# Reordering loads, the pairwise-term spread, the V transform and the A rounds across the five engine streams of the hand-synchronised CIN kernel

A Trainium2 kernel in raw Bass, reviewed for correctness before it was run.

## The reference

~~~python
import numpy as np
import jax
import jax.numpy as jnp
def _softmax(x, axis=-1):
    return jax.nn.softmax(x, axis=axis)
def _gelu(x):
    return jax.nn.gelu(x, approximate=True)
def _silu(x):
    return jax.nn.silu(x)
def _sigmoid(x):
    return jax.nn.sigmoid(x)
def _layernorm(x, axis=-1, eps=1e-05):
    m = jnp.mean(x, axis=axis, keepdims=True)
    v = jnp.var(x, axis=axis, keepdims=True)
    return (x - m) / jnp.sqrt(v + eps)
def _scatter_add(tgt, idx, src, axis=0):
    return tgt.at[idx].add(src)
def _segment_sum(src, seg, n):
    return jax.ops.segment_sum(src, seg, n)
kernel_name = 'mk_rec_standalone_d1_rec_r8_3d0e9f'
def setup_inputs(seed: int=0):
    np.random.seed(seed)
    _w = jnp.asarray
    def _rec_inputs():
        import jax
        import jax.numpy as jnp
        _rk = jax.random.key(seed)
        r_inputs = -0.000520686 + 1.00062 * jax.random.normal(jax.random.fold_in(_rk, 1), (512, 256), jnp.float32)
        return r_inputs
    r_inputs = _rec_inputs()
    def _L0_rec_setup():
        import jax, jax.numpy as jnp
        import numpy as np
        NUM_FIELDS = 32
        EMBED_DIM = 64
        CIN_UNITS = [128, 128, 128]
        BATCH = 1024
        key = jax.random.key(seed)
        ks = jax.random.split(key, 9)
        inputs = jax.random.normal(ks[0], (BATCH, NUM_FIELDS * EMBED_DIM), dtype=jnp.float32)
        W1 = jax.random.normal(ks[1], (CIN_UNITS[0], NUM_FIELDS * NUM_FIELDS), dtype=jnp.float32) * 0.02
        b1 = jax.random.normal(ks[2], (CIN_UNITS[0],), dtype=jnp.float32) * 0.02
        W2 = jax.random.normal(ks[3], (CIN_UNITS[1], NUM_FIELDS * CIN_UNITS[0]), dtype=jnp.float32) * 0.02
        b2 = jax.random.normal(ks[4], (CIN_UNITS[1],), dtype=jnp.float32) * 0.02
        W3 = jax.random.normal(ks[5], (CIN_UNITS[2], NUM_FIELDS * CIN_UNITS[1]), dtype=jnp.float32) * 0.02
        b3 = jax.random.normal(ks[6], (CIN_UNITS[2],), dtype=jnp.float32) * 0.02
        fc_W = jax.random.normal(ks[7], (1, sum(CIN_UNITS)), dtype=jnp.float32) * 0.02
        fc_b = jax.random.normal(ks[8], (1,), dtype=jnp.float32) * 0.02
        return {'inputs': inputs, 'W1': W1, 'b1': b1, 'W2': W2, 'b2': b2, 'W3': W3, 'b3': b3, 'fc_W': fc_W, 'fc_b': fc_b}
    _L0_rec_all = _L0_rec_setup()
    _L0_rec_in = {k: v for k, v in _L0_rec_all.items() if k in ('W1', 'b1', 'W2', 'b2', 'W3', 'b3', 'fc_W', 'fc_b')}
    del _L0_rec_all
    return {'r_inputs': r_inputs, 'L0_rec_W1': _L0_rec_in['W1'], 'L0_rec_b1': _L0_rec_in['b1'], 'L0_rec_W2': _L0_rec_in['W2'], 'L0_rec_b2': _L0_rec_in['b2'], 'L0_rec_W3': _L0_rec_in['W3'], 'L0_rec_b3': _L0_rec_in['b3'], 'L0_rec_fc_W': _L0_rec_in['fc_W'], 'L0_rec_fc_b': _L0_rec_in['fc_b']}
def reference(r_inputs, L0_rec_W1, L0_rec_b1, L0_rec_W2, L0_rec_b2, L0_rec_W3, L0_rec_b3, L0_rec_fc_W, L0_rec_fc_b):
    import jax
    import jax.numpy as jnp
    def _L0_rec_ref(inputs, W1, b1, W2, b2, W3, b3, fc_W, fc_b):
        import jax, jax.numpy as jnp
        import numpy as np
        NUM_FIELDS = 32
        EMBED_DIM = 64
        CIN_UNITS = [128, 128, 128]
        BATCH = 1024
        X0 = inputs.reshape(-1, NUM_FIELDS, EMBED_DIM)
        Xi = X0
        pools = []
        for W, b in ((W1, b1), (W2, b2), (W3, b3)):
            out_ch = W.shape[0]
            m = Xi.shape[1]
            Wr = W.reshape(out_ch, NUM_FIELDS, m)
            Xi = jnp.einsum('bhd,bmd,ohm->bod', X0, Xi, Wr) + b[None, :, None]
            pools.append(Xi.sum(axis=-1))
        concat = jnp.concatenate(pools, axis=-1)
        return concat @ fc_W.T + fc_b
    y = _L0_rec_ref(r_inputs, L0_rec_W1, L0_rec_b1, L0_rec_W2, L0_rec_b2, L0_rec_W3, L0_rec_b3, L0_rec_fc_W, L0_rec_fc_b)
    return y
_drawn_inputs = setup_inputs
def setup_inputs(seed=0):
    import zlib
    import numpy as np
    out = dict(_drawn_inputs(seed))
    spreads = {}
    factors = {}
    for name, (base, spread) in spreads.items():
        noise = np.random.default_rng([zlib.crc32(name.encode()), seed]).standard_normal(out[name].shape)
        drawn = base * np.exp(spread * noise) if base else spread * noise
        out[name] = jnp.asarray(drawn.astype(out[name].dtype))
    for name, factor in factors.items():
        out[name] = (out[name] * factor).astype(out[name].dtype)
    return out
~~~

## The kernel before

This version passed the check below.

~~~python
from contextlib import ExitStack
import concourse.bass as bass
from concourse import mybir
P = 128
B = 64
H = 32
D = 64
M = 128
COLS = B * D
N = 512
CHUNKS = COLS // N
J = 4
TILES = 4
HALF = H // 2
HALVES = 2
PER_HALF = TILES // HALVES
PAIRED = 4
EVEN, LIN = TILES, TILES + 2
W_PARTS, A_PARTS = TILES + 2, TILES + 3
TERM_HI, TERM_LO, TERM_HI2, TERMS = 0, 32, 64, 96
PICKED = 6
X_BUFS = 4
ROUNDS, FIELDS = 4, 4
EXT = H + HALF
FC2_COL = EXT - 1
V_COLS = 64
def cin_kernel(nc, x, xl, xr, w1, w2, w3, vecs, fc_b, out):
    f32 = mybir.dt.float32
    f32r = mybir.dt.float32r
    ALU = mybir.AluOpType
    ACT = mybir.ActivationFunctionType
    AX = mybir.AxisListType
    scratch = nc.dram_tensor("a_by_fields", (EXT * EXT, M), f32, kind="Internal").ap()
    ctx = ExitStack()
    with ctx:
        def sb(name, shape, dt=f32):
            return ctx.enter_context(nc.sbuf_tensor(name, shape, dt))
        def pb(name, shape):
            return ctx.enter_context(nc.psum_tensor(name, shape, f32))
        def sem(name):
            return ctx.enter_context(nc.semaphore(name))
        early = ExitStack()
        def early_sb(name, shape, dt=f32):
            return early.enter_context(nc.sbuf_tensor(name, shape, dt))
        per_chunk = 2 * TILES * N
        early_sb("features_of_chunks_0_to_3", [P, 4 * per_chunk])
        w3_sb = early_sb("w3_sb", [P, H, M])
        w2_sb = early_sb("w2_sb", [P, H * M])
        w1_sb = early_sb("w1_sb", [P, 2, W_PARTS, M])
        f1 = early_sb("f1", [P, A_PARTS, M])
        f2 = early_sb("f2", [P, W_PARTS, M])
        ident = early_sb("ident", [P, P])
        spread = early_sb("spread", [P, PAIRED, P], f32r)
        vt_sb = early_sb("vt_sb", [P, M])
        early_sb("rest_of_chunk_6", [P, per_chunk - (3 * W_PARTS + A_PARTS + 2 + PAIRED) * M])
        x16 = early_sb("x16", [P, 2, N])
        z16_hi = early_sb("z16_hi", [P, N], f32r)
        z16_lo = early_sb("z16_lo", [P, N], f32r)
        at_sb = early_sb("at_sb", [P, ROUNDS, N])
        early.close()
        blank = at_sb[:, 1, :].bitcast(mybir.dt.bfloat16)
        feat = sb("feat", [P, CHUNKS, 2, TILES, N], f32r)
        x1 = sb("x1", [P, CHUNKS, N])
        xs = sb("xs", [P, CHUNKS, N], f32r)
        zz = sb("zz", [TERMS, PAIRED, N], f32r)
        x_in = sb("x_in", [P, X_BUFS, N])
        r_in = sb("r_in", [P, 2, TILES, N])
        w1_hi = sb("w1_hi", [P, W_PARTS, M], f32r)
        w1_lo = sb("w1_lo", [P, TILES, M], f32r)
        a_hi = sb("a_hi", [P, A_PARTS, M], f32r)
        a_lo = sb("a_lo", [P, TILES, M], f32r)
        pick32 = sb("pick32", [P, EXT])
        pick = sb("pick", [P, TILES, P], f32r)
        window = sb("window", [P, 2 * H - 1])
        v_st = sb("v_st", [P, V_COLS])
        v_rep = sb("v_rep", [P, H, 4])
        vec = sb("vec", [P, 6])
        b23 = sb("b23", [P, 2])
        q_sb = sb("q_sb", [P, 1])
        ones = sb("ones", [P, 1])
        xsum = sb("xsum", [P, B])
        total = sb("total", [P, B])
        y_sb = sb("y_sb", [1, B])
        fcb_sb = sb("fcb_sb", [1, 1])
        z_ps = pb("z_ps", [P, 2, PER_HALF, N])
        x1_ps = [pb("x1_ps0", [P, N]), pb("x1_ps1", [P, N])]
        a_ps = pb("a_ps", [P, 2, N])
        vt_ps = a_ps[:, 0, 0:M]
        v_ps = a_ps[:, 1, 0:P]
        q_ps = a_ps[:, 1, N - 1:N]
        y_ps = x1_ps[0][0:1, 0:B]
        x_here = [sem(f"x_here{i}") for i in range(X_BUFS)]
        r_here = [sem(f"r_here{i}") for i in range(2)]
        vec_in, w1_in, x16_in, xp_in = sem("vec_in"), sem("w1_in"), sem("x16_in"), sem("xp_in")
        w3_in = [sem(f"w3_in{i}") for i in range(4)]
        w2_in = [sem(f"w2_in{i}") for i in range(ROUNDS)]
        zz_ready, zz_saved, w1_rest_in, out_done = sem("zz_ready"), sem("zz_saved"), sem("w1_rest_in"), sem("out_done")
        a_out, f_main_in, f_rest_in = sem("a_out"), sem("f_main_in"), sem("f_rest_in")
        xs_hi, xs_lo, picked = sem("xs_hi"), sem("xs_lo"), sem("picked")
        z_done, hi_done = sem("z_done"), sem("hi_done")
        lo_done = [sem("lo_done_a"), sem("lo_done_b")]
        z16_done, hi16_done, lo16_done, xsum_done = sem("z16_done"), sem("hi16_done"), sem("lo16_done"), sem("xsum_done")
        pick32_done, pick_done = sem("pick32_done"), sem("pick_done")
        ident_done, ones_done, window_done = sem("ident_done"), sem("ones_done"), sem("window_done")
        spread_done, blank_done = sem("spread_done"), sem("blank_done")
        zeros_done, fcb_in = sem("zeros_done"), sem("fcb_in")
        fc2_done, b23_done = sem("fc2_done"), sem("b23_done")
        w_sum, w_hi_done, w_lo_done = sem("w_sum"), sem("w_hi_done"), sem("w_lo_done")
        w_rest_sum = sem("w_rest_sum")
        f_sum, a_hi_done, a_lo_done = sem("f_sum"), sem("a_hi_done"), sem("a_lo_done")
        vt_ready, vt_saved, v_ready, v_saved = sem("vt_ready"), sem("vt_saved"), sem("v_ready"), sem("v_saved")
        q_ready, q_saved, a_ready, a_saved = sem("q_ready"), sem("q_saved"), sem("a_ready"), sem("a_saved")
        x1_ready, x1_saved = sem("x1_ready"), sem("x1_saved")
        b_ready, prod_done, acc_done = sem("b_ready"), sem("prod_done"), sem("acc_done")
        last_done = sem("last_done")
        total_done, y_ready, y_done = sem("total_done"), sem("y_ready"), sem("y_done")
        ZEROS, A_OUT, F_MAIN, F_REST = 4, 16 * 12, 16 * 2 * J, 16 * 5
        def of_half(half):
            return slice(half * PER_HALF, (half + 1) * PER_HALF)
        def count(c, half):
            return HALVES * c + half + 1
        def features_free(engine, c):
            if c == 4:
                engine.wait_ge(vt_ready, 1)
            if c == 5:
                engine.wait_ge(a_ready, ROUNDS)
            if c == 6:
                engine.wait_ge(a_lo_done, 2)
                engine.wait_ge(w_lo_done, 2)
                engine.wait_ge(v_ready, 1)
                engine.wait_ge(zz_ready, 2)
            if c == 7:
                engine.wait_ge(xsum_done, 4)
                engine.wait_ge(a_out, A_OUT)
        def field_bank(c, half):
            return z_ps[:, (c + half) % 2, :, :]
        def z_of(c, half):
            if half == 0:
                return field_bank(c, 0)
            if c < PICKED:
                return r_in[:, 1, of_half(c % 2), :]
            return r_in[:, c % 2, of_half(1), :]
        block = ctx.enter_context(nc.Block())
        @block.sync
        def _(sp):
            def load_x(c):
                if c >= X_BUFS:
                    sp.wait_ge(z_done, count(c - X_BUFS, 1))
                    sp.wait_ge(xs_lo, c - X_BUFS + 1)
                sp.dma_start(x_in[:, c % X_BUFS, :], xl[:, c * N:(c + 1) * N]).then_inc(x_here[c % X_BUFS], 16)
            def load_right(c):
                if c % 2 == 0:
                    sp.wait_ge(spread_done, 3)
                else:
                    sp.wait_ge(hi_done, count(PICKED - 1, 1))
                    sp.wait_ge(lo_done[1], PICKED)
                sp.dma_start(r_in[:, c % 2, :, :], xr[c]).then_inc(r_here[c % 2], 16)
            def load_w3(i):
                part = slice(i * 2 * M, (i + 1) * 2 * M)
                sp.dma_start(w3_sb[:, :, :].rearrange("q (g i) o -> q g (i o)", g=4)[:, :, part],
                             w3.rearrange("q (g io) -> q g io", g=4)[:, :, part]).then_inc(w3_in[i], 16)
            def load_w2(t):
                part = slice(t * N, (t + 1) * N)
                sp.dma_start(w2_sb[:, :].rearrange("o (g n) -> o g n", g=2)[:, :, part],
                             w2.rearrange("o (g n) -> o g n", g=2)[:, :, part]).then_inc(w2_in[t], 16)
            def store_a(rows, g, t, left):
                sp.dma_start(bass.AP(scratch.tensor, (left + FIELDS * t) * M, [[EXT * M, rows], [1, FIELDS * M]]),
                             at_sb[64 * g:64 * g + rows, t, :]).then_inc(a_out, 16)
            load_x(0)
            sp.dma_start(w1_sb[:, :, 0:TILES, :], w1[:, :, 0:TILES, :]).then_inc(w1_in, 16)
            load_x(1)
            load_w3(0)
            load_w3(1)
            load_x(2)
            load_w3(2)
            load_w3(3)
            load_x(3)
            load_w2(0)
            load_w2(1)
            load_x(4)
            load_w2(2)
            load_w2(3)
            sp.dma_start(w1_sb[:, :, EVEN:, :], w1[:, :, EVEN:, :]).then_inc(w1_rest_in, 16)
            load_x(5)
            load_x(6)
            for t in range(ROUNDS):
                sp.wait_ge(a_saved, t + 1)
                store_a(EXT, 0, t, 0)
                store_a(EXT, 1, t, HALF)
                store_a(H, 0, t, H)
            sp.wait_ge(zeros_done, ZEROS)
            sp.wait_ge(a_out, A_OUT)
            for j in range(J):
                sp.dma_start(f1[H * j:H * j + H, 0:TILES, :], bass.AP(
                    scratch.tensor, EXT * TILES * j * M, [[(EXT + 1) * M, H], [EXT * M, TILES], [1, M]])).then_inc(f_main_in, 16)
            for e in range(2):
                for f, first in ((f1, HALF * EXT), (f2, HALF)):
                    sp.dma_start(f[e:TERMS:2, EVEN + e, :], bass.AP(
                        scratch.tensor, first * M, [[0, 3], [(EXT + 1) * M, HALF], [1, M]])).then_inc(f_rest_in, 16)
            sp.dma_start(f1[0:TERMS, LIN, :], bass.AP(
                scratch.tensor, FC2_COL * EXT * M, [[0, 3], [M, H], [1, M]])).then_inc(f_rest_in, 16)
            load_right(PICKED)
            sp.wait_ge(lo16_done, 1)
            sp.dma_start(x16[:, :, :].rearrange("p g n -> p (g n)"),
                         x.rearrange("h (c n) -> (h c) n", c=4)).then_inc(xp_in, 16)
            load_x(7)
            load_right(PICKED + 1)
            sp.dma_start(fcb_sb[:, :], fc_b).then_inc(fcb_in, 16)
            sp.wait_ge(y_done, 1)
            sp.dma_start(out, y_sb[:, :]).then_inc(out_done, 16)
            sp.wait_ge(out_done, 16)
        @block.gpsimd
        def _(pool):
            def split_x(c):
                pool.wait_ge(x_here[c % X_BUFS], 16 * (c // X_BUFS + 1))
                pool.wait_ge(xs_hi, c + 1)
                rows = slice(TERM_LO, TERM_LO + H)
                nc.gpsimd.tensor_tensor(xs[rows, c, :], x_in[rows, c % X_BUFS, :], xs[rows, c, :].bitcast(f32),
                                        ALU.subtract).then_inc(xs_lo, 1)
            def lo(c):
                features_free(pool, c)
                pool.wait_ge(hi_done, count(c, 1))
                nc.gpsimd.tensor_tensor(feat[:, c, 1, of_half(1), :], z_of(c, 1),
                                        feat[:, c, 0, of_half(1), :].bitcast(f32), ALU.subtract).then_inc(lo_done[1], 1)
            def gather(c):
                pool.wait_ge(prod_done, c + 1)
                if c > 1:
                    pool.wait_ge(acc_done, c - 1)
                nc.gpsimd.tensor_tensor(x1[:, 0, :], x1[:, 0, :], x1[:, c, :], ALU.add).then_inc(acc_done, 1)
            nc.gpsimd.memset(pick32[:, :], 0.0).then_inc(pick32_done, 1)
            for i, base in enumerate((0, H, -H)):
                pool.wait_ge(pick32_done, i + 1)
                nc.gpsimd.affine_select(out=pick32[0:2 * H, :], in_=pick32[0:2 * H, :], compare_op=ALU.not_equal,
                                        fill=1.0, base=base, pattern=[[-1, EXT]],
                                        channel_multiplier=1).then_inc(pick32_done, 1)
            nc.gpsimd.memset(r_in[:, 0, 0, :], 0.0).then_inc(spread_done, 1)
            nc.gpsimd.memset(window[:, :], 0.0).then_inc(zeros_done, 1)
            nc.gpsimd.memset(v_st[:, :], 0.0).then_inc(zeros_done, 1)
            nc.gpsimd.memset(f1[:, EVEN:LIN, :], 0.0).then_inc(zeros_done, 1)
            nc.gpsimd.memset(f2[:, :, :], 0.0).then_inc(zeros_done, 1)
            nc.gpsimd.memset(ones[:, :], 1.0).then_inc(ones_done, 1)
            nc.gpsimd.memset(ident[:, :], 0.0).then_inc(ident_done, 1)
            pool.wait_ge(ident_done, 1)
            nc.gpsimd.affine_select(out=ident[:, :], in_=ident[:, :], compare_op=ALU.not_equal, fill=1.0,
                                    base=0, pattern=[[-1, P]], channel_multiplier=1).then_inc(ident_done, 1)
            pool.wait_ge(spread_done, 1)
            spread32 = r_in[:, 0, 0, :].rearrange("p (t i h) -> p t i h", t=PAIRED, i=4)
            twice = spread32[:, :, 0:3:2, :]
            nc.gpsimd.affine_select(out=twice, in_=twice, compare_op=ALU.not_equal, fill=1.0, base=0,
                                    pattern=[[-1, PAIRED], [0, 2], [-PAIRED, H]],
                                    channel_multiplier=1).then_inc(spread_done, 1)
            pool.wait_ge(spread_done, 2)
            nc.gpsimd.tensor_copy(spread[:, :, :].rearrange("p t c -> p (t c)"), r_in[:, 0, 0, :]).then_inc(spread_done, 1)
            pool.wait_ge(vec_in, 16)
            pool.wait_ge(zeros_done, 2)
            nc.gpsimd.tensor_copy(window[:, H - 1:H], vec[:, 5:6]).then_inc(window_done, 1)
            nc.gpsimd.tensor_copy(v_st[:, FC2_COL:FC2_COL + 1], vec[:, 4:5]).then_inc(fc2_done, 1)
            nc.gpsimd.tensor_scalar(b23[:, :], vec[:, 1:3], float(D), 0.0, ALU.mult, ALU.add).then_inc(b23_done, 1)
            pool.wait_ge(w1_in, 16)
            nc.gpsimd.tensor_tensor(w1_sb[:, 0, 0:TILES, :], w1_sb[:, 0, 0:TILES, :], w1_sb[:, 1, 0:TILES, :],
                                    ALU.add).then_inc(w_sum, 1)
            pool.wait_ge(hi16_done, 1)
            pool.wait_ge(w_sum, 1)
            nc.gpsimd.tensor_tensor(z16_lo[:, :], x16[:, 0, :], z16_hi[:, :].bitcast(f32),
                                    ALU.subtract).then_inc(lo16_done, 1)
            pool.wait_ge(lo16_done, 1)
            pool.wait_ge(xs_lo, 1)
            split_x(1)
            pool.wait_ge(xs_lo, 2)
            split_x(2)
            pool.wait_ge(xs_lo, 3)
            lo(0)
            pool.wait_ge(lo_done[1], 1)
            split_x(3)
            pool.wait_ge(xs_lo, 4)
            lo(1)
            pool.wait_ge(lo_done[1], 2)
            split_x(4)
            pool.wait_ge(xs_lo, 5)
            lo(2)
            pool.wait_ge(lo_done[1], 3)
            split_x(5)
            pool.wait_ge(xs_lo, 6)
            lo(3)
            lo(4)
            lo(5)
            pool.wait_ge(lo_done[1], 6)
            split_x(6)
            pool.wait_ge(xp_in, 16)
            pool.wait_ge(xs_lo, 7)
            xp = x16[:, :, :].rearrange("p g (d b) -> p (g d) b", b=B)
            left, steps = D // 8, 0
            while left:
                if steps:
                    pool.wait_ge(xsum_done, steps)
                dst = xp[:, 0:left, :] if left > 1 else xsum[:, :].rearrange("p (n b) -> p n b", n=1)
                nc.gpsimd.tensor_tensor(dst, xp[:, 0:left, :], xp[:, left:2 * left, :],
                                        ALU.add).then_inc(xsum_done, 1)
                left, steps = left // 2, steps + 1
            lo(6)
            pool.wait_ge(xsum_done, 4)
            pool.wait_ge(lo_done[1], 7)
            split_x(7)
            pool.wait_ge(xs_lo, CHUNKS)
            lo(7)
            for c in range(1, CHUNKS - 1):
                gather(c)
        @block.scalar
        def _(act):
            def copy(dst, src):
                return nc.scalar.activation(dst, src, ACT.Copy)
            def split_x(c):
                act.wait_ge(x_here[c % X_BUFS], 16 * (c // X_BUFS + 1))
                copy(xs[:, c, :], x_in[:, c % X_BUFS, :]).then_inc(xs_hi, 1)
            def hi(c, half):
                if half == 0:
                    features_free(act, c)
                act.wait_ge(z_done, count(c, half))
                copy(feat[:, c, 0, of_half(half), :], z_of(c, half)).then_inc(hi_done, 1)
            def save_x1(c):
                act.wait_ge(x1_ready, c + 1)
                nc.scalar.activation(x1[:, c, :], x1_ps[c % 2][:, :], ACT.Identity,
                                     bias=vec[:, 0:1]).then_inc(x1_saved, 1)
            def save_a(t):
                act.wait_ge(a_ready, t + 1)
                copy(at_sb[:, t, :], a_ps[:, t % 2, :]).then_inc(a_saved, 1)
            def save_zz(i):
                act.wait_ge(zz_ready, i + 1)
                copy(zz[:, 2 * i:2 * i + 2, :], a_ps[0:TERMS, :, :]).then_inc(zz_saved, 1)
            act.dma_start(x16[:, :, :], bass.AP(x.tensor, 0, [[N, P], [HALF * COLS, 2], [1, N]])).then_inc(x16_in, 16)
            act.dma_start(vec[:, :], vecs).then_inc(vec_in, 16)
            act.wait_ge(pick32_done, 4)
            shifted = bass.AP(pick32[:, :].tensor, 0, [list(pick32[:, :].ap[0]), [1, TILES], [TILES, J], [1, H]])
            copy(pick[:, :, :].rearrange("p k (j h) -> p k j h", j=J), shifted).then_inc(pick_done, 1)
            split_x(0)
            act.wait_ge(z16_done, 1)
            copy(z16_hi[:, :], x16[:, 0, :]).then_inc(hi16_done, 1)
            split_x(1)
            act.wait_ge(w_sum, 1)
            copy(w1_hi[:, 0:TILES, :], w1_sb[:, 0, 0:TILES, :]).then_inc(w_hi_done, 1)
            hi(0, 0)
            hi(0, 1)
            save_zz(0)
            split_x(2)
            hi(1, 0)
            hi(1, 1)
            split_x(3)
            act.wait_ge(vt_ready, 1)
            copy(vt_sb[:, :], vt_ps).then_inc(vt_saved, 1)
            act.wait_ge(v_ready, 1)
            act.wait_ge(zeros_done, 2)
            v_by_field = v_ps.rearrange("o (g c) -> o g c", g=4)[:, :, 0:8]
            copy(v_st[:, 0:H].rearrange("o (g c) -> o g c", g=4), v_by_field).then_inc(v_saved, 1)
            copy(v_st[:, H:H + 8], v_by_field[:, 0, :]).then_inc(v_saved, 1)
            copy(v_st[:, H + 8:H + 15], v_by_field[:, 1, 0:7]).then_inc(v_saved, 1)
            hi(2, 0)
            split_x(4)
            hi(2, 1)
            save_a(0)
            save_a(1)
            hi(3, 0)
            act.wait_ge(w_rest_sum, 1)
            copy(w1_hi[:, EVEN:, :], w1_sb[:, 0, EVEN:, :]).then_inc(w_hi_done, 1)
            split_x(5)
            save_a(2)
            save_a(3)
            hi(3, 1)
            hi(4, 0)
            act.wait_ge(vec_in, 16)
            save_x1(0)
            hi(4, 1)
            save_x1(1)
            save_zz(1)
            act.wait_ge(zeros_done, ZEROS)
            act.wait_ge(a_out, A_OUT)
            for j in range(J):
                k = 1 if j == 0 else 0
                act.dma_start(f2[H * j:H * j + H, k:TILES, :], bass.AP(
                    scratch.tensor, (TILES * j + k) * M, [[(EXT + 1) * M, H], [1, (TILES - k) * M]])).then_inc(f_main_in, 16)
            hi(5, 0)
            hi(5, 1)
            act.wait_ge(v_saved, 1)
            copy(v_rep[:, :, :], v_st[:, 0:H].rearrange("o (h r) -> o h r", r=1).to_broadcast(
                [P, H, 4])).then_inc(v_saved, 1)
            save_x1(2)
            act.wait_ge(f_sum, 1)
            copy(a_hi[:, 0:TILES, :], f1[:, 0:TILES, :]).then_inc(a_hi_done, 1)
            save_x1(3)
            act.wait_ge(f_sum, 2)
            copy(a_hi[0:TERMS, TILES:, :], f1[0:TERMS, TILES:, :]).then_inc(a_hi_done, 1)
            split_x(6)
            save_x1(4)
            act.wait_ge(q_ready, 1)
            copy(q_sb[:, :], q_ps).then_inc(q_saved, 1)
            hi(6, 0)
            hi(6, 1)
            split_x(7)
            hi(7, 0)
            hi(7, 1)
            save_x1(5)
            save_x1(6)
            save_x1(7)
        @block.vector
        def _(dve):
            def mult(c, half):
                tiles = of_half(half)
                dve.wait_ge(x_here[c % X_BUFS], 16 * (c // X_BUFS + 1))
                if c < PICKED:
                    dve.wait_ge(picked, count(c, half))
                    right = field_bank(c, half)
                    if half == 1 and c >= 2:
                        dve.wait_ge(hi_done, count(c - 2, 1))
                        dve.wait_ge(lo_done[1], c - 1)
                else:
                    dve.wait_ge(r_here[c % 2], 16)
                    right = r_in[:, c % 2, tiles, :]
                    if half == 0:
                        dve.wait_ge(z_done, count(c - 1, 1))
                        dve.wait_ge(lo_done[0], c - 1)
                left = x_in[:, c % X_BUFS, :].rearrange("p (k n) -> p k n", k=1).to_broadcast([P, PER_HALF, N])
                nc.vector.tensor_tensor(z_of(c, half), left, right, ALU.mult).then_inc(z_done, 1)
            def lo(c):
                features_free(dve, c)
                dve.wait_ge(z_done, count(c, 0))
                dve.wait_ge(hi_done, count(c, 0))
                nc.vector.tensor_tensor(feat[:, c, 1, of_half(0), :], z_of(c, 0),
                                        feat[:, c, 0, of_half(0), :].bitcast(f32), ALU.subtract).then_inc(lo_done[0], 1)
            def chunk(c):
                mult(c, 0)
                mult(c, 1)
                lo(c)
            def main_lo(whole, main_hi, main_lo, done):
                nc.vector.tensor_tensor(main_lo[:, :, :], whole[:, 0:TILES, :], main_hi[:, 0:TILES, :].bitcast(f32),
                                        ALU.subtract).then_inc(done, 1)
            def rest_lo(whole, main_hi, done):
                rows = slice(TERM_HI2, TERMS)
                nc.vector.tensor_tensor(main_hi[rows, EVEN:, :], whole[rows, EVEN:, :],
                                        main_hi[rows, EVEN:, :].bitcast(f32), ALU.subtract).then_inc(done, 1)
            def rest_sum():
                dve.wait_ge(w1_rest_in, 16)
                nc.vector.tensor_tensor(w1_sb[:, 0, EVEN:, :], w1_sb[:, 0, EVEN:, :], w1_sb[:, 1, EVEN:, :],
                                        ALU.add).then_inc(w_rest_sum, 1)
            def product(c):
                dve.wait_ge(x1_saved, c + 1)
                dve.wait_ge(b_ready, c + 1)
                nc.vector.scalar_tensor_tensor(out=x1[:, c, :], in0=a_ps[:, c % 2, :], scalar=vec[:, 3:4],
                                               in1=x1[:, c, :], op0=ALU.add, op1=ALU.mult).then_inc(prod_done, 1)
            nc.vector.memset(blank[:, 0:N], 0.0).then_inc(blank_done, 1)
            dve.wait_ge(x_here[0], 16)
            dve.wait_ge(xs_hi, 1)
            rows = slice(TERM_LO, TERM_LO + H)
            nc.vector.tensor_tensor(xs[rows, 0, :], x_in[rows, 0, :], xs[rows, 0, :].bitcast(f32),
                                    ALU.subtract).then_inc(xs_lo, 1)
            dve.wait_ge(x16_in, 16)
            nc.vector.tensor_tensor(x16[:, 0, :], x16[:, 0, :], x16[:, 1, :], ALU.mult).then_inc(z16_done, 1)
            mult(0, 0)
            mult(0, 1)
            lo(0)
            dve.wait_ge(w_hi_done, 1)
            main_lo(w1_sb[:, 0, :, :], w1_hi, w1_lo, w_lo_done)
            chunk(1)
            chunk(2)
            mult(3, 0)
            rest_sum()
            mult(3, 1)
            lo(3)
            dve.wait_ge(w_hi_done, 2)
            rest_lo(w1_sb[:, 0, :, :], w1_hi, w_lo_done)
            chunk(4)
            chunk(5)
            dve.wait_ge(f_main_in, F_MAIN)
            nc.vector.tensor_tensor(f1[:, 0:TILES, :], f1[:, 0:TILES, :], f2[:, 0:TILES, :], ALU.add).then_inc(f_sum, 1)
            dve.wait_ge(f_rest_in, F_REST)
            nc.vector.tensor_tensor(f1[0:TERMS, EVEN:LIN, :], f1[0:TERMS, EVEN:LIN, :], f2[0:TERMS, EVEN:, :],
                                    ALU.add).then_inc(f_sum, 1)
            dve.wait_ge(f_sum, 1)
            dve.wait_ge(a_hi_done, 1)
            main_lo(f1, a_hi, a_lo, a_lo_done)
            dve.wait_ge(f_sum, 2)
            dve.wait_ge(a_hi_done, 2)
            rest_lo(f1, a_hi, a_lo_done)
            chunk(6)
            product(0)
            product(1)
            chunk(7)
            for c in range(2, CHUNKS - 1):
                product(c)
            dve.wait_ge(acc_done, CHUNKS - 2)
            nc.vector.tensor_reduce(total[:, :], x1[:, 0, :].rearrange("p (d b) -> p b d", b=B),
                                    axis=AX.X, op=ALU.add).then_inc(total_done, 1)
            dve.wait_ge(x1_saved, CHUNKS)
            dve.wait_ge(b_ready, CHUNKS)
            for half in range(HALVES):
                cols = slice(half * N // 2, (half + 1) * N // 2)
                nc.vector.scalar_tensor_tensor(out=x1[:, CHUNKS - 1, cols], in0=a_ps[:, (CHUNKS - 1) % 2, cols],
                                               scalar=vec[:, 3:4], in1=x1[:, CHUNKS - 1, cols], op0=ALU.add,
                                               op1=ALU.mult).then_inc(last_done, 1)
            dve.wait_ge(y_ready, 1)
            dve.wait_ge(fcb_in, 16)
            nc.vector.tensor_scalar(y_sb[:, :], y_ps, fcb_sb[:, 0:1], 0.0, ALU.add, ALU.add).then_inc(y_done, 1)
        @block.tensor
        def _(pe):
            def keep_clock(times):
                for _ in range(times):
                    nc.tensor.matmul(x1_ps[1][:, :], blank[:, 0:M], blank[:, 0:N], start=True, stop=True)
            def pick_right(c, half):
                pe.wait_ge(xs_lo, c + 1)
                if c >= 1 and half == 0:
                    pe.wait_ge(z_done, count(c - 1, 1))
                if c >= 1 and half == 1:
                    pe.wait_ge(lo_done[0], c)
                for k in range(PER_HALF):
                    last = nc.tensor.matmul(field_bank(c, half)[:, k, :], pick[:, half * PER_HALF + k, :], xs[:, c, :],
                                            start=True, stop=True)
                last.then_inc(picked, 1)
            def terms(bank, c, half, weights, part, start=False):
                for k in range(half * PER_HALF, (half + 1) * PER_HALF):
                    nc.tensor.matmul(bank, weights[:, k, :], feat[:, c, part, k, :],
                                     start=(start and k == 0), stop=False)
            def x1_main(c, half):
                if c >= 2 and half == 0:
                    pe.wait_ge(x1_saved, c - 1)
                pe.wait_ge(w_hi_done, 1)
                pe.wait_ge(hi_done, count(c, half))
                terms(x1_ps[c % 2][:, :], c, half, w1_hi, 0, start=(half == 0))
            def x1_low_weights(c, half):
                pe.wait_ge(hi_done, count(c, half))
                pe.wait_ge(w_lo_done, 1)
                terms(x1_ps[c % 2][:, :], c, half, w1_lo, 0)
            def x1_hi(c, half):
                x1_main(c, half)
                x1_low_weights(c, half)
            def x1_lo(c, half):
                pe.wait_ge(lo_done[half], c + 1)
                terms(x1_ps[c % 2][:, :], c, half, w1_hi, 1)
            def x1_tail(c):
                pe.wait_ge(zz_saved, c % PAIRED // 2 + 1)
                pe.wait_ge(w_hi_done, 2)
                pe.wait_ge(w_lo_done, 2)
                nc.tensor.matmul(x1_ps[c % 2][:, :], w1_hi[0:TERMS, EVEN + c // PAIRED, :], zz[:, c % PAIRED, :],
                                 start=False, stop=True).then_inc(x1_ready, 1)
            def x1_product(c):
                for half in range(HALVES):
                    x1_hi(c, half)
                    x1_lo(c, half)
                x1_tail(c)
            def a_product(c):
                bank = a_ps[:, c % 2, :]
                if c >= 2:
                    pe.wait_ge(prod_done, c - 1)
                if c == 1:
                    pe.wait_ge(q_saved, 1)
                pe.wait_ge(a_hi_done, 1)
                for half in range(HALVES):
                    pe.wait_ge(hi_done, count(c, half))
                    pe.wait_ge(lo_done[half], c + 1)
                    terms(bank, c, half, a_hi, 0, start=(half == 0))
                    terms(bank, c, half, a_hi, 1)
                pe.wait_ge(a_lo_done, 1)
                for half in range(HALVES):
                    terms(bank, c, half, a_lo, 0)
                pe.wait_ge(xs_lo, c + 1)
                pe.wait_ge(a_lo_done, 2)
                nc.tensor.matmul(bank, a_hi[0:TERMS, LIN, :], xs[0:TERMS, c, :], start=False, stop=False)
                nc.tensor.matmul(bank, a_hi[0:TERMS, EVEN + c // PAIRED, :], zz[:, c % PAIRED, :],
                                 start=False, stop=True).then_inc(b_ready, 1)
            def v_part(n):
                if n == 0:
                    pe.wait_ge(window_done, 1)
                    pe.wait_ge(zz_saved, 1)
                pe.wait_ge(w3_in[n], 16)
                for i in range(2 * n, 2 * n + 2):
                    for g in range(4):
                        last = nc.tensor.matmul(vt_ps[32 * g:32 * g + 32, :], window[:, H - 1 - i:2 * H - 1 - i],
                                                w3_sb[:, 8 * g + i, :], start=(i == 0), stop=(i == 7))
                if n == 3:
                    last.then_inc(vt_ready, 1)
            def spread16(i):
                if i == 0:
                    pe.wait_ge(spread_done, 3)
                    pe.wait_ge(lo16_done, 1)
                else:
                    pe.wait_ge(a_saved, ROUNDS)
                for t in range(2):
                    rows = a_ps[0:TERMS, t, :]
                    nc.tensor.matmul(rows, spread[:, 2 * i + t, 0:TERMS], z16_hi[:, :], start=True, stop=False)
                    last = nc.tensor.matmul(rows, spread[:, 2 * i + t, H:H + TERMS], z16_lo[:, :], start=False, stop=True)
                last.then_inc(zz_ready, 1)
            def a_round(t):
                pe.wait_ge(w2_in[t], 16)
                if t == 0:
                    pe.wait_ge(v_saved, 3)
                    pe.wait_ge(fc2_done, 1)
                if t >= 2:
                    pe.wait_ge(a_saved, t - 1)
                for g in range(2):
                    first = HALF * M * g + N * t
                    last = nc.tensor.matmul(a_ps[64 * g:64 * g + 64, t % 2, :], v_st[:, :],
                                            w2_sb[:, first:first + N], start=True, stop=True)
                last.then_inc(a_ready, 1)
            pe.wait_ge(blank_done, 1)
            keep_clock(11)
            pe.wait_ge(pick_done, 1)
            pick_right(0, 0)
            pick_right(0, 1)
            keep_clock(6)
            spread16(0)
            x1_main(0, 0)
            pick_right(1, 0)
            pick_right(1, 1)
            x1_main(0, 1)
            x1_lo(0, 0)
            x1_low_weights(0, 0)
            x1_low_weights(0, 1)
            v_part(0)
            v_part(1)
            v_part(2)
            pick_right(2, 0)
            pick_right(2, 1)
            v_part(3)
            pe.wait_ge(ident_done, 2)
            pe.wait_ge(vt_saved, 1)
            nc.tensor.transpose(v_ps, vt_sb[:, :], ident[:, :]).then_inc(v_ready, 1)
            x1_lo(0, 1)
            pick_right(3, 0)
            a_round(0)
            a_round(1)
            x1_hi(1, 0)
            pick_right(3, 1)
            a_round(2)
            a_round(3)
            pick_right(4, 0)
            x1_lo(1, 0)
            pick_right(4, 1)
            x1_hi(1, 1)
            x1_lo(1, 1)
            x1_tail(0)
            x1_tail(1)
            spread16(1)
            pick_right(5, 0)
            x1_hi(2, 0)
            x1_lo(2, 0)
            pick_right(5, 1)
            x1_hi(2, 1)
            x1_lo(2, 1)
            x1_tail(2)
            x1_product(3)
            x1_product(4)
            pe.wait_ge(v_saved, 4)
            pe.wait_ge(zz_saved, 2)
            nc.tensor.matmul(q_ps, v_rep[:, :, :].rearrange("p h r -> p (h r)"), vec[:, 1:2],
                             start=True, stop=True).then_inc(q_ready, 1)
            a_product(0)
            a_product(1)
            x1_product(5)
            a_product(2)
            x1_product(6)
            a_product(3)
            x1_product(7)
            for c in range(4, CHUNKS - 1):
                a_product(c)
            pe.wait_ge(x1_saved, CHUNKS - 1)
            pe.wait_ge(b23_done, 1)
            pe.wait_ge(xsum_done, 4)
            for i in range(2):
                fc = bass.AP(vec[:, :].tensor, 4 + i, [list(vec[:, :].ap[0]), [0, B]])
                nc.tensor.matmul(y_ps, b23[:, i:i + 1], fc, start=(i == 0), stop=False)
            nc.tensor.matmul(y_ps, q_sb[:, :], xsum[:, :], start=False, stop=False)
            a_product(CHUNKS - 1)
            pe.wait_ge(ones_done, 1)
            pe.wait_ge(total_done, 1)
            nc.tensor.matmul(y_ps, ones[:, :], total[:, :], start=False, stop=False)
            for d in range(N // B):
                if d % (N // B // HALVES) == 0:
                    pe.wait_ge(last_done, d // (N // B // HALVES) + 1)
                last = nc.tensor.matmul(y_ps, ones[:, :], x1[:, CHUNKS - 1, d * B:(d + 1) * B],
                                        start=False, stop=(d == N // B - 1))
            last.then_inc(y_ready, 1)
def fields():
    left = [[h for j in range(J) for h in range(H)] for k in range(TILES)]
    right = [[(h + TILES * j + k) % H for j in range(J) for h in range(H)] for k in range(TILES)]
    for e in range(2):
        rows = [p // 2 % HALF if p < TERMS and p % 2 == e else None for p in range(P)]
        left.append(rows)
        right.append([None if h is None else h + HALF for h in rows])
    return left, right
def kernel(**inputs):
    import numpy as np
    import concourse.bacc as bacc
    from concourse import mybir as _mybir
    from concourse.bass_utils import run_bass_kernel_spmd
    x = np.ascontiguousarray(np.asarray(inputs["r_inputs"]).reshape(B, H, D).transpose(1, 2, 0).reshape(H, COLS))
    left, right = fields()
    w1_in = np.asarray(inputs["L0_rec_W1"]).reshape(M, H, H)
    w1 = np.zeros((P, 2, W_PARTS, M), np.float32)
    for k in range(W_PARTS):
        for p in range(P):
            if left[k][p] is not None:
                w1[p, 0, k] = w1_in[:, left[k][p], right[k][p]]
                if left[k][p] != right[k][p]:
                    w1[p, 1, k] = w1_in[:, right[k][p], left[k][p]]
    vectors = [inputs["L0_rec_b1"], inputs["L0_rec_b2"], inputs["L0_rec_b3"]]
    vectors += list(np.asarray(inputs["L0_rec_fc_W"]).reshape(3, M))
    arrays = {
        "x": x,
        "xl": np.ascontiguousarray(x[left[0]]),
        "xr": np.ascontiguousarray(x[np.array(right[:TILES])].reshape(TILES, P, CHUNKS, N).transpose(2, 1, 0, 3)),
        "w1": w1,
        "w2": np.ascontiguousarray(inputs["L0_rec_W2"]),
        "w3": np.ascontiguousarray(inputs["L0_rec_W3"]),
        "vecs": np.ascontiguousarray(np.stack([np.asarray(v) for v in vectors], axis=1)),
        "fc_b": np.ascontiguousarray(np.asarray(inputs["L0_rec_fc_b"]).reshape(1, 1)),
    }
    nc = bacc.Bacc("TRN2", target_bir_lowering=False, num_devices=1)
    args = [nc.dram_tensor(n, a.shape, _mybir.dt.from_np(a.dtype), kind="ExternalInput").ap()
            for n, a in arrays.items()]
    args.append(nc.dram_tensor("y", (1, B), _mybir.dt.float32, kind="ExternalOutput").ap())
    cin_kernel(nc, *args)
    r = run_bass_kernel_spmd(nc, [arrays], core_ids=[0])
    return r.results[0]["y"].reshape(B, 1)
~~~

## The change

The change reorders the startup and middle of the kernel so that the main chunk pipeline gets going sooner. The x16 load moves to the SP queue behind the first x loads, z16 and its high/low split move later, and `spread16(0)` moves behind the V transform, so `a_ps` is used in the order vt, v, spread, A rounds. The waits on `a_ps` are swapped to match: `spread16(0)` waits for `v_saved`, and `a_round(0)` waits for `zz_saved`. `x1_product(5)` and `x1_product(6)` are also issued earlier, the first so that PE has work while the A features are prepared.

~~~diff
--- before.py
+++ after.py
@@ -169,19 +169,20 @@
             load_x(0)
             sp.dma_start(w1_sb[:, :, 0:TILES, :], w1[:, :, 0:TILES, :]).then_inc(w1_in, 16)
             load_x(1)
             load_w3(0)
+            load_x(2)
             load_w3(1)
-            load_x(2)
+            sp.dma_start(x16[:, :, :], bass.AP(x.tensor, 0, [[N, P], [HALF * COLS, 2], [1, N]])).then_inc(x16_in, 16)
+            load_x(3)
             load_w3(2)
             load_w3(3)
-            load_x(3)
+            sp.dma_start(w1_sb[:, :, EVEN:, :], w1[:, :, EVEN:, :]).then_inc(w1_rest_in, 16)
             load_w2(0)
+            load_x(4)
             load_w2(1)
-            load_x(4)
             load_w2(2)
             load_w2(3)
-            sp.dma_start(w1_sb[:, :, EVEN:, :], w1[:, :, EVEN:, :]).then_inc(w1_rest_in, 16)
             load_x(5)
             load_x(6)
             for t in range(ROUNDS):
                 sp.wait_ge(a_saved, t + 1)
@@ -238,44 +239,43 @@
             nc.gpsimd.memset(v_st[:, :], 0.0).then_inc(zeros_done, 1)
             nc.gpsimd.memset(f1[:, EVEN:LIN, :], 0.0).then_inc(zeros_done, 1)
             nc.gpsimd.memset(f2[:, :, :], 0.0).then_inc(zeros_done, 1)
             nc.gpsimd.memset(ones[:, :], 1.0).then_inc(ones_done, 1)
-            nc.gpsimd.memset(ident[:, :], 0.0).then_inc(ident_done, 1)
-            pool.wait_ge(ident_done, 1)
-            nc.gpsimd.affine_select(out=ident[:, :], in_=ident[:, :], compare_op=ALU.not_equal, fill=1.0,
-                                    base=0, pattern=[[-1, P]], channel_multiplier=1).then_inc(ident_done, 1)
             pool.wait_ge(spread_done, 1)
             spread32 = r_in[:, 0, 0, :].rearrange("p (t i h) -> p t i h", t=PAIRED, i=4)
             twice = spread32[:, :, 0:3:2, :]
             nc.gpsimd.affine_select(out=twice, in_=twice, compare_op=ALU.not_equal, fill=1.0, base=0,
                                     pattern=[[-1, PAIRED], [0, 2], [-PAIRED, H]],
                                     channel_multiplier=1).then_inc(spread_done, 1)
             pool.wait_ge(spread_done, 2)
             nc.gpsimd.tensor_copy(spread[:, :, :].rearrange("p t c -> p (t c)"), r_in[:, 0, 0, :]).then_inc(spread_done, 1)
+            pool.wait_ge(w1_in, 16)
+            nc.gpsimd.tensor_tensor(w1_sb[:, 0, 0:TILES, :], w1_sb[:, 0, 0:TILES, :], w1_sb[:, 1, 0:TILES, :],
+                                    ALU.add).then_inc(w_sum, 1)
+            pool.wait_ge(w_sum, 1)
+            pool.wait_ge(xs_lo, 1)
+            split_x(1)
+            pool.wait_ge(xs_lo, 2)
             pool.wait_ge(vec_in, 16)
             pool.wait_ge(zeros_done, 2)
             nc.gpsimd.tensor_copy(window[:, H - 1:H], vec[:, 5:6]).then_inc(window_done, 1)
             nc.gpsimd.tensor_copy(v_st[:, FC2_COL:FC2_COL + 1], vec[:, 4:5]).then_inc(fc2_done, 1)
-            nc.gpsimd.tensor_scalar(b23[:, :], vec[:, 1:3], float(D), 0.0, ALU.mult, ALU.add).then_inc(b23_done, 1)
-            pool.wait_ge(w1_in, 16)
-            nc.gpsimd.tensor_tensor(w1_sb[:, 0, 0:TILES, :], w1_sb[:, 0, 0:TILES, :], w1_sb[:, 1, 0:TILES, :],
-                                    ALU.add).then_inc(w_sum, 1)
-            pool.wait_ge(hi16_done, 1)
-            pool.wait_ge(w_sum, 1)
-            nc.gpsimd.tensor_tensor(z16_lo[:, :], x16[:, 0, :], z16_hi[:, :].bitcast(f32),
-                                    ALU.subtract).then_inc(lo16_done, 1)
-            pool.wait_ge(lo16_done, 1)
-            pool.wait_ge(xs_lo, 1)
-            split_x(1)
-            pool.wait_ge(xs_lo, 2)
+            nc.gpsimd.memset(ident[:, :], 0.0).then_inc(ident_done, 1)
+            pool.wait_ge(ident_done, 1)
+            nc.gpsimd.affine_select(out=ident[:, :], in_=ident[:, :], compare_op=ALU.not_equal, fill=1.0,
+                                    base=0, pattern=[[-1, P]], channel_multiplier=1).then_inc(ident_done, 1)
+            lo(0)
+            pool.wait_ge(lo_done[1], 1)
             split_x(2)
             pool.wait_ge(xs_lo, 3)
-            lo(0)
-            pool.wait_ge(lo_done[1], 1)
             split_x(3)
             pool.wait_ge(xs_lo, 4)
             lo(1)
             pool.wait_ge(lo_done[1], 2)
+            pool.wait_ge(hi16_done, 1)
+            nc.gpsimd.tensor_tensor(z16_lo[:, :], x16[:, 0, :], z16_hi[:, :].bitcast(f32),
+                                    ALU.subtract).then_inc(lo16_done, 1)
+            pool.wait_ge(lo16_done, 1)
             split_x(4)
             pool.wait_ge(xs_lo, 5)
             lo(2)
             pool.wait_ge(lo_done[1], 3)
@@ -285,10 +285,11 @@
             lo(4)
             lo(5)
             pool.wait_ge(lo_done[1], 6)
             split_x(6)
+            pool.wait_ge(xs_lo, 7)
+            nc.gpsimd.tensor_scalar(b23[:, :], vec[:, 1:3], float(D), 0.0, ALU.mult, ALU.add).then_inc(b23_done, 1)
             pool.wait_ge(xp_in, 16)
-            pool.wait_ge(xs_lo, 7)
             xp = x16[:, :, :].rearrange("p g (d b) -> p (g d) b", b=B)
             left, steps = D // 8, 0
             while left:
                 if steps:
@@ -326,50 +327,49 @@
                 copy(at_sb[:, t, :], a_ps[:, t % 2, :]).then_inc(a_saved, 1)
             def save_zz(i):
                 act.wait_ge(zz_ready, i + 1)
                 copy(zz[:, 2 * i:2 * i + 2, :], a_ps[0:TERMS, :, :]).then_inc(zz_saved, 1)
-            act.dma_start(x16[:, :, :], bass.AP(x.tensor, 0, [[N, P], [HALF * COLS, 2], [1, N]])).then_inc(x16_in, 16)
             act.dma_start(vec[:, :], vecs).then_inc(vec_in, 16)
             act.wait_ge(pick32_done, 4)
             shifted = bass.AP(pick32[:, :].tensor, 0, [list(pick32[:, :].ap[0]), [1, TILES], [TILES, J], [1, H]])
             copy(pick[:, :, :].rearrange("p k (j h) -> p k j h", j=J), shifted).then_inc(pick_done, 1)
             split_x(0)
-            act.wait_ge(z16_done, 1)
-            copy(z16_hi[:, :], x16[:, 0, :]).then_inc(hi16_done, 1)
             split_x(1)
             act.wait_ge(w_sum, 1)
             copy(w1_hi[:, 0:TILES, :], w1_sb[:, 0, 0:TILES, :]).then_inc(w_hi_done, 1)
             hi(0, 0)
             hi(0, 1)
-            save_zz(0)
             split_x(2)
             hi(1, 0)
+            split_x(3)
             hi(1, 1)
-            split_x(3)
+            act.wait_ge(z16_done, 1)
+            copy(z16_hi[:, :], x16[:, 0, :]).then_inc(hi16_done, 1)
             act.wait_ge(vt_ready, 1)
             copy(vt_sb[:, :], vt_ps).then_inc(vt_saved, 1)
+            hi(2, 0)
+            split_x(4)
+            hi(2, 1)
             act.wait_ge(v_ready, 1)
             act.wait_ge(zeros_done, 2)
             v_by_field = v_ps.rearrange("o (g c) -> o g c", g=4)[:, :, 0:8]
             copy(v_st[:, 0:H].rearrange("o (g c) -> o g c", g=4), v_by_field).then_inc(v_saved, 1)
             copy(v_st[:, H:H + 8], v_by_field[:, 0, :]).then_inc(v_saved, 1)
             copy(v_st[:, H + 8:H + 15], v_by_field[:, 1, 0:7]).then_inc(v_saved, 1)
-            hi(2, 0)
-            split_x(4)
-            hi(2, 1)
-            save_a(0)
-            save_a(1)
+            save_zz(0)
             hi(3, 0)
             act.wait_ge(w_rest_sum, 1)
             copy(w1_hi[:, EVEN:, :], w1_sb[:, 0, EVEN:, :]).then_inc(w_hi_done, 1)
+            hi(3, 1)
+            save_a(0)
             split_x(5)
+            save_a(1)
+            hi(4, 0)
             save_a(2)
             save_a(3)
-            hi(3, 1)
-            hi(4, 0)
+            hi(4, 1)
             act.wait_ge(vec_in, 16)
             save_x1(0)
-            hi(4, 1)
             save_x1(1)
             save_zz(1)
             act.wait_ge(zeros_done, ZEROS)
             act.wait_ge(a_out, A_OUT)
@@ -450,16 +450,16 @@
             dve.wait_ge(xs_hi, 1)
             rows = slice(TERM_LO, TERM_LO + H)
             nc.vector.tensor_tensor(xs[rows, 0, :], x_in[rows, 0, :], xs[rows, 0, :].bitcast(f32),
                                     ALU.subtract).then_inc(xs_lo, 1)
-            dve.wait_ge(x16_in, 16)
-            nc.vector.tensor_tensor(x16[:, 0, :], x16[:, 0, :], x16[:, 1, :], ALU.mult).then_inc(z16_done, 1)
             mult(0, 0)
             mult(0, 1)
             lo(0)
             dve.wait_ge(w_hi_done, 1)
             main_lo(w1_sb[:, 0, :, :], w1_hi, w1_lo, w_lo_done)
             chunk(1)
+            dve.wait_ge(x16_in, 16)
+            nc.vector.tensor_tensor(x16[:, 0, :], x16[:, 0, :], x16[:, 1, :], ALU.mult).then_inc(z16_done, 1)
             chunk(2)
             mult(3, 0)
             rest_sum()
             mult(3, 1)
@@ -566,9 +566,8 @@
                                  start=False, stop=True).then_inc(b_ready, 1)
             def v_part(n):
                 if n == 0:
                     pe.wait_ge(window_done, 1)
-                    pe.wait_ge(zz_saved, 1)
                 pe.wait_ge(w3_in[n], 16)
                 for i in range(2 * n, 2 * n + 2):
                     for g in range(4):
                         last = nc.tensor.matmul(vt_ps[32 * g:32 * g + 32, :], window[:, H - 1 - i:2 * H - 1 - i],
@@ -578,8 +577,9 @@
             def spread16(i):
                 if i == 0:
                     pe.wait_ge(spread_done, 3)
                     pe.wait_ge(lo16_done, 1)
+                    pe.wait_ge(v_saved, 3)
                 else:
                     pe.wait_ge(a_saved, ROUNDS)
                 for t in range(2):
                     rows = a_ps[0:TERMS, t, :]
@@ -588,9 +588,9 @@
                 last.then_inc(zz_ready, 1)
             def a_round(t):
                 pe.wait_ge(w2_in[t], 16)
                 if t == 0:
-                    pe.wait_ge(v_saved, 3)
+                    pe.wait_ge(zz_saved, 1)
                     pe.wait_ge(fc2_done, 1)
                 if t >= 2:
                     pe.wait_ge(a_saved, t - 1)
                 for g in range(2):
@@ -602,60 +602,60 @@
             keep_clock(11)
             pe.wait_ge(pick_done, 1)
             pick_right(0, 0)
             pick_right(0, 1)
-            keep_clock(6)
-            spread16(0)
+            keep_clock(8)
             x1_main(0, 0)
             pick_right(1, 0)
+            x1_main(0, 1)
             pick_right(1, 1)
-            x1_main(0, 1)
             x1_lo(0, 0)
+            v_part(0)
+            v_part(1)
             x1_low_weights(0, 0)
             x1_low_weights(0, 1)
-            v_part(0)
-            v_part(1)
+            x1_lo(0, 1)
+            pick_right(2, 0)
             v_part(2)
-            pick_right(2, 0)
+            v_part(3)
             pick_right(2, 1)
-            v_part(3)
+            x1_hi(1, 0)
+            x1_hi(1, 1)
             pe.wait_ge(ident_done, 2)
             pe.wait_ge(vt_saved, 1)
             nc.tensor.transpose(v_ps, vt_sb[:, :], ident[:, :]).then_inc(v_ready, 1)
-            x1_lo(0, 1)
+            x1_lo(1, 0)
             pick_right(3, 0)
+            spread16(0)
+            x1_lo(1, 1)
+            pick_right(3, 1)
             a_round(0)
             a_round(1)
-            x1_hi(1, 0)
-            pick_right(3, 1)
+            pick_right(4, 0)
+            pick_right(4, 1)
             a_round(2)
             a_round(3)
-            pick_right(4, 0)
-            x1_lo(1, 0)
-            pick_right(4, 1)
-            x1_hi(1, 1)
-            x1_lo(1, 1)
             x1_tail(0)
             x1_tail(1)
+            pick_right(5, 0)
             spread16(1)
-            pick_right(5, 0)
             x1_hi(2, 0)
             x1_lo(2, 0)
             pick_right(5, 1)
             x1_hi(2, 1)
             x1_lo(2, 1)
             x1_tail(2)
             x1_product(3)
             x1_product(4)
+            x1_product(5)
             pe.wait_ge(v_saved, 4)
             pe.wait_ge(zz_saved, 2)
             nc.tensor.matmul(q_ps, v_rep[:, :, :].rearrange("p h r -> p (h r)"), vec[:, 1:2],
                              start=True, stop=True).then_inc(q_ready, 1)
             a_product(0)
             a_product(1)
-            x1_product(5)
+            x1_product(6)
             a_product(2)
-            x1_product(6)
             a_product(3)
             x1_product(7)
             for c in range(4, CHUNKS - 1):
                 a_product(c)
~~~

## The check

The check is the build for the chip, then a run in the instruction-level simulator with its race detector on. The run must end, and the outputs must be finite and agree with the reference within bounds. The ways it can end:

A. it passes
B. a data race: two accesses to the same memory (SBUF, PSUM or DRAM) that nothing orders, a PSUM bank conflict among them
C. a semaphore race: a wait that different increments can meet, or an increment or clear that is not ordered with a wait and can change what the wait sees
D. deadlock or hang: instructions wait on each other for ever, whether the build finds the cycle, the simulator stops, or the run times out
E. NaN or inf turns up in an output or on the way
F. wrong values: finite, but they differ from the reference by more than the check allows
G. a read of memory that was never written or still holds another tile's data, or an access out of bounds
H. the build refuses the kernel: no space, an operand or instruction that the hardware rules do not allow, or a check of the builder such as low-precision accumulation
I. the chip stops the program with an error

## The review, before the run

**`a_ps` banks (riskiest, since their order of use is reversed).**
- `v_part` is now the first writer of bank 0. Dropping `pe.wait_ge(zz_saved, 1)` there is sound because nothing touches `a_ps` before it.
- ACT reads `vt_ps` after `vt_ready`. PE waits `vt_saved, 1` before the transpose into bank 1.
- ACT's three `v_st` copies raise `v_saved` to 3. `spread16(0)` waits `v_saved, 3` before writing rows 0:96 of both banks, so neither the vt nor the v readout overlaps it.
- `save_zz(0)` reads both banks, and `a_round(0)` waits `zz_saved, 1`. `a_round(2)` and `a_round(3)` wait `a_saved` 1 and 2, and `spread16(1)` waits `a_saved` 4.
- The q matmul waits `zz_saved, 2`, and `a_product(1)` waits `q_saved`.
- `a_round` no longer names `v_saved`, but PE has already waited for it in `spread16(0)`, earlier in the same stream. Column 47 of `v_st` is covered by `fc2_done`.
- Between `v_part(0)` and `v_part(3)` only `x1_ps` and `z_ps` are written, so no `start` disturbs the open vt accumulation.

**`z_ps`.** The `pick_right` calls still run (0,0), (0,1), …, (5,1), so the `picked` counts match `count(c, half)`. Half 0 waits for the previous chunk's second multiply. Half 1 waits `lo_done[0], c`, which itself follows `hi_done`. ACT still issues `hi` in increasing order.

**`x1_ps`.** `keep_clock(8)` precedes the chunk 1 `start` on PE. Chunks 0 and 1 each get every term before their tails. `x1_product(5)` waits `x1_saved` 4, and `x1_product(6)` waits 5.

**x16 and z16.** The chain is the SP load, `x16_in`, the DVE multiply, `z16_done`, the ACT copy, `hi16_done`, the Pool subtract and `lo16_done`. SP waits `lo16_done` before reloading x16. `spread16` sees `z16_hi` through `lo16_done`.

**Overlaid early buffers.** Chunk 4 (w3) waits `vt_ready`, and chunk 5 (w2) waits `a_ready` 4. Chunk 6 waits `a_lo_done`, `w_lo_done`, `v_ready` and `zz_ready` 2. Chunk 7 waits `xsum_done` 4 and `a_out` 192; ACT has also passed `zz_ready` 2 before overwriting z16. The later `ident` build still precedes the transpose through `ident_done` 2.

**x_in and r_in.** `load_x(4)` moves ahead of `load_w2(1)` with `z_done` 2 and `xs_lo` 1 unchanged. `mult(2,1)` reuses its `r_in` half after `hi_done` 2 and `lo_done[1]` 1. Pool now produces the latter earlier.

**Semaphores.** `xs_lo` is raised by DVE once and then by Pool. `pool.wait_ge(xs_lo, 1)` still stands before `split_x(1)`, so the two cannot swap. The other moved counters keep their producers and order.

**Deadlock (least trust).** The tightest stretch runs through chunks 2 to 4.
- ACT stops at `vt_ready` before `hi(2, 0)`. PE reaches `v_part(3)` needing, among others, `xs_lo` 3, `z_done` 4, `lo_done[1]` 1 and the w3 loads, and the three counts come from chunks 0 and 1 and `split_x(2)`.
- ACT stops at `v_ready` after `hi(2, 1)`. PE needs `lo_done[0]` 2, `hi_done` 4 and `vt_saved`, all already reachable.
- `spread16(0)` needs `lo16_done`. Pool needs `hi_done` 4 and `hi16_done`, both issued on ACT before the vt copy.
- `save_a(0)` follows `hi(3, 1)`, which needs `picked` 8. PE issues that pick before `a_round(0)`.
- `save_a(2)` needs `a_round(2)`, behind `pick_right(4, 1)`. That pick needs `xs_lo` 5 and `lo_done[0]` 4, and both come from earlier work.
- `save_zz(1)` needs `pick_right(5, 0)` with `xs_lo` 6 and `z_done` 10, and `a_saved` 4. ACT has issued `split_x(5)` and every `save_a` by then.
- Later, ACT waits `q_ready` after `save_x1(4)`. PE reaches q after `x1_product(5)`, which needs `x1_saved` 4 and chunk 5 features only.
- `x1_product(7)` needs `save_x1(5)`, which sits after `hi(7, 1)`. That depends on products 0 and 1, whose A products PE issues earlier.

No cycle appears.

**Numerics and shapes.** The terms and operands are the same, and only the summation order in PSUM differs slightly. The x16 access pattern ends at element 131071 of 131072.

Chances: A 0.90, B 0.04, C 0.01, D 0.02, E 0.005, F 0.01, G 0.005, H 0.005, I 0.005.

Forecast: A

## The result

The version passed the check. It also gave the right result on a Trainium2 chip.

## An earlier try

An earlier version of this change failed with a semaphore race:

~~~text
SemaphoreRace: Pool (I-149) increments semaphore 126:xs_lo from 1 to 2 and is not ordered after PE (I-523)'s wait for it >= 1, which can be met by DVE (I-366) (incremented it to 1) and also by this update: on hardware the wait may pass after either.
~~~

From that version to this one:

~~~diff
--- before.py
+++ after.py
@@ -252,7 +252,9 @@
             nc.gpsimd.tensor_tensor(w1_sb[:, 0, 0:TILES, :], w1_sb[:, 0, 0:TILES, :], w1_sb[:, 1, 0:TILES, :],
                                     ALU.add).then_inc(w_sum, 1)
             pool.wait_ge(w_sum, 1)
+            pool.wait_ge(xs_lo, 1)
             split_x(1)
+            pool.wait_ge(xs_lo, 2)
             pool.wait_ge(vec_in, 16)
             pool.wait_ge(zeros_done, 2)
             nc.gpsimd.tensor_copy(window[:, H - 1:H], vec[:, 5:6]).then_inc(window_done, 1)
@@ -262,20 +264,20 @@
             nc.gpsimd.affine_select(out=ident[:, :], in_=ident[:, :], compare_op=ALU.not_equal, fill=1.0,
                                     base=0, pattern=[[-1, P]], channel_multiplier=1).then_inc(ident_done, 1)
             lo(0)
-            pool.wait_ge(xs_lo, 2)
+            pool.wait_ge(lo_done[1], 1)
             split_x(2)
             pool.wait_ge(xs_lo, 3)
             split_x(3)
-            pool.wait_ge(lo_done[1], 1)
+            pool.wait_ge(xs_lo, 4)
             lo(1)
+            pool.wait_ge(lo_done[1], 2)
             pool.wait_ge(hi16_done, 1)
             nc.gpsimd.tensor_tensor(z16_lo[:, :], x16[:, 0, :], z16_hi[:, :].bitcast(f32),
                                     ALU.subtract).then_inc(lo16_done, 1)
-            pool.wait_ge(xs_lo, 4)
+            pool.wait_ge(lo16_done, 1)
             split_x(4)
-            pool.wait_ge(lo_done[1], 2)
+            pool.wait_ge(xs_lo, 5)
             lo(2)
-            pool.wait_ge(xs_lo, 5)
             pool.wait_ge(lo_done[1], 3)
             split_x(5)
             pool.wait_ge(xs_lo, 6)
@@ -284,9 +286,9 @@
             lo(5)
             pool.wait_ge(lo_done[1], 6)
             split_x(6)
+            pool.wait_ge(xs_lo, 7)
             nc.gpsimd.tensor_scalar(b23[:, :], vec[:, 1:3], float(D), 0.0, ALU.mult, ALU.add).then_inc(b23_done, 1)
             pool.wait_ge(xp_in, 16)
-            pool.wait_ge(xs_lo, 7)
             xp = x16[:, :, :].rearrange("p g (d b) -> p (g d) b", b=B)
             left, steps = D // 8, 0
             while left:
@@ -375,7 +377,6 @@
                 k = 1 if j == 0 else 0
                 act.dma_start(f2[H * j:H * j + H, k:TILES, :], bass.AP(
                     scratch.tensor, (TILES * j + k) * M, [[(EXT + 1) * M, H], [1, (TILES - k) * M]])).then_inc(f_main_in, 16)
-            save_zz(1)
             hi(5, 0)
             hi(5, 1)
             act.wait_ge(v_saved, 1)
~~~

## Which parts matter

Each of these was run through the same check:

- the change without its part at lines 173 to 254 (from `load_w3(1)`) of the kernel before: failed with a data race ("RaceCondition: Single-core race (core 0) / READ(ident) without proper synchronization with prior op WRITE(ident) which is Pool instruction #22, but this READ is only synchronized with Pool instructions through #18. / Prior Instruction I-152 :  PL Memset out=[dt.float32@ident_set:[[128, 128], [1, 128]]] mode=Const constant=0  update:S[ident_done]++1")
- the change without its part at lines 258 to 290 (from `nc.gpsimd.tensor_scalar(b23[:, :], vec[:, 1:3], float(D), 0.0, ALU.mul`) of the kernel before: failed with a data race ("RaceCondition: Single-core race (core 0) / WRITE(w1_sb) without proper synchronization with prior op READ(w1_sb) which is Activation instruction #5, but this WRITE is only synchronized with Activation instructions through #4. / Prior Instruction I-257 : ACT Activation wait:S[w_sum]>=1 out=[dt.float32r@w1_hi_set:[[768, 128], [1, 512]]] in=[dt.float32@w1_sb_set:[[1536, 128], [1, 512]], 0, 1, 0] func=ActivationFunctionType.Copy  update:S[w_hi_done]++1")
- the change without its part at lines 330 to 360 (from `act.dma_start(x16[:, :, :], bass.AP(x.tensor, 0, [[N, P], [HALF * COLS`) of the kernel before: failed with a data race ("RaceCondition: Single-core race (core 0) / WRITE(x16) without proper synchronization with prior op WRITE(x16) that updates x16_in to 16, but this WRITE only waited on x16_in >= 0. Both are SDMA packets (numbered per (queue, engine) ring, over the whole run, in the order their producers registered them): prior is packets on HWDGE queue of Activation (qActDynamicHW) engines 0,1,2,3,4,5,6,7,8,9,10,11,12,13,14,15 (#0 on engine 0); current is packets on HWDGE queue of SP (qSPDynamicHW) engines 0,1,2,3,4,5,6,7,8,9,10,11,12,13,14,15 (#6 on engine 0): different ")

## Why

**Order of use of `a_ps`.** The two banks of `a_ps` now serve vt (bank 0), v (bank 1), the first spread, then the A rounds. Four waits carry this order:
- Before the transpose, PE waits `pe.wait_ge(vt_saved, 1)`.
- `spread16(0)` waits `pe.wait_ge(v_saved, 3)`. ACT reaches 3 only after its three `v_st` copies out of `v_ps`.
- `a_round(0)` waits `pe.wait_ge(zz_saved, 1)`, which `save_zz(0)` raises after reading rows 0 to 95 of both banks.
- `spread16(1)` waits `pe.wait_ge(a_saved, ROUNDS)`.

Two slips lay close here; neither was run.
- Keeping the old waits in `spread16` and `a_round` would let the spread's `start=True` matmuls write bank 1 while ACT reads `v_ps`.
- Keeping `pe.wait_ge(zz_saved, 1)` in `v_part` would hang. `v_part(0)` now stands before `spread16(0)` in PE's stream. It would wait for `save_zz(0)`, which waits for the first `zz_ready` increment, and that comes from the later `spread16(0)`.

**`xs_lo` has two producers.** DVE raises it to 1, and Pool raises it from then on. The earlier try ran `split_x(1)` without first waiting for DVE's increment. The detector refused it: Pool's step from 1 to 2 was "not ordered after PE (I-523)'s wait for it >= 1". PE's wait of 1 belongs to `pick_right(0, ...)` and must mean that chunk 0's low part is written.

In this version `pool.wait_ge(xs_lo, 1)` stands in front of `split_x(1)`, so DVE's increment comes before any of Pool's, and PE's wait cannot pass without it. The same revision moved other Pool waits and removed a second `save_zz(1)`. No run of those edits alone is shown. The second call would have written `zz[:, 2:4, :]` again, while `x1_tail(2)` waits only for `zz_saved` 2, which the first of the two calls raises.

**Work moved to another place must leave its old place.** Three runs with a part left out each leave an operation in the program twice, and each also doubles or drops other operations:
- Without the part from `load_w3(1)`, the old `ident` build stays beside the new one. The new build's `pool.wait_ge(ident_done, 1)` is already met by the old memset, so the new `affine_select` reads `ident` without waiting for the second memset. The report does not name the reader; PE's transpose does not fit, because it comes after `pick_right(2, 0)`, whose wait for `xs_lo` 3 puts it behind both builds in Pool's stream.
- Without the Pool part from the `b23` line, the `w1_sb` sum runs twice. ACT's copy into `w1_hi` needs only `w_sum` at 1, so the second sum writes what ACT may still be reading.
- Without the ACT part, both ACT and SP load x16. The report shows SP's write waiting on `x16_in >= 0`.

In the full change each of these operations occurs once, so the thresholds of `ident_done` and `w_sum` again name one event each.

**No cycle where ACT waits for V.** ACT issues `hi(1, 1)` and the `z16_hi` copy before `act.wait_ge(vt_ready, 1)`, and `hi(2, 0)` and `hi(2, 1)` before `act.wait_ge(v_ready, 1)`. PE therefore finds what `v_part(3)`, the transpose and `spread16(0)` need. `save_a(2)` stands after `hi(4, 0)` on ACT. PE issues `pick_right(4, 0)`, which that step needs, before `a_round(2)`.

**x16 used twice.** SP's second load into x16 waits `sp.wait_ge(lo16_done, 1)`. That follows DVE's product, ACT's `z16_hi` and Pool's `z16_lo`, so the later position of z16 is harmless.

**What is not settled.** The DVE and PE parts have no run with them left out. The need for the `v_saved` and `zz_saved` exchange therefore rests on reading the code, and the earlier `x1_product(5)` and `x1_product(6)` are covered only by that reading and by the pass of the whole change. No timing is shown, so nothing says whether the new order is faster.

## On a chip

A simulator pass leaves open how real timing treats PSUM banks that several engines use in turn. The Trainium skill's page "PSUM — Partial Sum Buffer" says that an overlap of two engines in one bank and quadrant raises an error and can spoil data. The reported chip result was right, but how many runs stand behind it is not shown.

## The review in hindsight

The forecast was right. Two steps decided it. The first was following `a_ps` through its new order and matching every handover to a wait. The second was the `xs_lo` line: "`pool.wait_ge(xs_lo, 1)` still stands before `split_x(1)`, so the two cannot swap." The earlier try lacked this wait, and its message names the hazard that the wait removes.

The deadlock walk through chunks 2 to 4 also agrees with the pass.

One sentence was loose: "The other moved counters keep their producers and order." `x16_in` did change its producer, from ACT's queue to SP's. The review names the SP load elsewhere, but it does not check that the old ACT load is gone. The run with the ACT part left out shows that the leftover load would have been a race. The diff's removed `act.dma_start(x16[:, :, :], ...` line closes the point.

## What to carry to other kernels

When work moves between places or queues, check that the old copy is gone: three partial versions raced with a leftover copy, two of them because a wait threshold was met by the first copy before the second wrote, and one because two loads wrote the same buffer with no wait between them. When a semaphore has two producers and a consumer waits for less than their total, check that the increments are ordered, for example by a wait of the second producer for the first's value, or the consumer's wait can be met by the wrong one. When the order of use of a shared PSUM bank is reversed, check every handover wait against the new order, and look for an old wait that now depends on a later instruction of the same stream.
